# Macaron block kernel: hand-ordered start-up, shorter lag between the two score passes, and a dedicated finish for the last batch

A Trainium2 kernel in Tile, reviewed for correctness before it was run.

## The reference

~~~python
import numpy as np
import jax
import jax.numpy as jnp
def _softmax(x, axis=-1):
    return jax.nn.softmax(x, axis=axis)
def _gelu(x):
    return jax.nn.gelu(x, approximate=True)
def _silu(x):
    return jax.nn.silu(x)
def _sigmoid(x):
    return jax.nn.sigmoid(x)
def _layernorm(x, axis=-1, eps=1e-05):
    m = jnp.mean(x, axis=axis, keepdims=True)
    v = jnp.var(x, axis=axis, keepdims=True)
    return (x - m) / jnp.sqrt(v + eps)
def _scatter_add(tgt, idx, src, axis=0):
    return tgt.at[idx].add(src)
def _segment_sum(src, seg, n):
    return jax.ops.segment_sum(src, seg, n)
kernel_name = 'mk_macaron_d1_jaxref_r8_867f2d'
def setup_inputs(seed: int=0):
    np.random.seed(seed)
    _w = jnp.asarray
    def _L0_attn_setup():
        import jax, jax.numpy as jnp
        import numpy as np
        B, L, D = (2, 256, 128)
        H, HD = (16, 64)
        LD = 32
        key = jax.random.key(seed)
        ks = jax.random.split(key, 6)
        s = lambda fan_in: 1.0 / np.sqrt(fan_in)
        x_bld = jax.random.normal(ks[0], (B, L, D), dtype=jnp.float32)
        Wq = jax.random.normal(ks[1], (D, H, HD), dtype=jnp.float32) * s(D)
        Wkv_down = jax.random.normal(ks[2], (D, LD), dtype=jnp.float32) * s(D)
        Wk_up = jax.random.normal(ks[3], (LD, H, HD), dtype=jnp.float32) * s(LD)
        Wv_up = jax.random.normal(ks[4], (LD, H, HD), dtype=jnp.float32) * s(LD)
        Wout = jax.random.normal(ks[5], (H, HD, D), dtype=jnp.float32) * s(H * HD)
        return {'x_bld': x_bld, 'Wq': Wq, 'Wkv_down': Wkv_down, 'Wk_up': Wk_up, 'Wv_up': Wv_up, 'Wout': Wout}
    _L0_attn_in = _L0_attn_setup()
    def _L0_ffn_setup():
        import jax, jax.numpy as jnp
        import numpy as np
        INT4_QMAX = 7.0
        def simulate_quantize_int4(w):
            scale = jnp.max(jnp.abs(w)) / INT4_QMAX
            q = jnp.clip(jnp.round(w / scale), -8.0, 7.0)
            return q * scale
        key = jax.random.key(seed)
        k_x, k_w, k_bias, k_a, k_b = jax.random.split(key, 5)
        d_in, features, rank = (128, 128, 16)
        x = jax.random.normal(k_x, (4, 1024, d_in), dtype=jnp.float32)
        kernel = jax.random.normal(k_w, (d_in, features), dtype=jnp.float32)
        bias = jax.random.normal(k_bias, (features,), dtype=jnp.float32)
        a = jax.random.normal(k_a, (d_in, rank), dtype=jnp.float32) * (1.0 / np.sqrt(d_in))
        b = jax.random.normal(k_b, (rank, features), dtype=jnp.float32) * 0.01
        return {'x': x, 'kernel': kernel, 'bias': bias, 'a': a, 'b': b}
    _L0_ffn_in = _L0_ffn_setup()
    _d = {'L0_attn_x_bld': _L0_attn_in['x_bld'], 'L0_attn_Wq': _L0_attn_in['Wq'], 'L0_attn_Wkv_down': _L0_attn_in['Wkv_down'], 'L0_attn_Wk_up': _L0_attn_in['Wk_up'], 'L0_attn_Wv_up': _L0_attn_in['Wv_up'], 'L0_attn_Wout': _L0_attn_in['Wout'], 'L0_ffn_kernel': _L0_ffn_in['kernel'], 'L0_ffn_bias': _L0_ffn_in['bias'], 'L0_ffn_a': _L0_ffn_in['a'], 'L0_ffn_b': _L0_ffn_in['b']}
    _x0 = _d['L0_attn_x_bld']
    _d['L0_attn_x_bld'] = jax.random.normal(jax.random.fold_in(jax.random.key(seed), 1), (16, 512, 128), dtype=_x0.dtype)
    del _x0
    return _d
def reference(L0_attn_x_bld, L0_attn_Wq, L0_attn_Wkv_down, L0_attn_Wk_up, L0_attn_Wv_up, L0_attn_Wout, L0_ffn_kernel, L0_ffn_bias, L0_ffn_a, L0_ffn_b):
    def _L0_attn_ref(x_bld, Wq, Wkv_down, Wk_up, Wv_up, Wout):
        import jax, jax.numpy as jnp
        import numpy as np
        B, L, D = (2, 256, 128)
        H, HD = (16, 64)
        LD = 32
        q_blhd = jnp.einsum('bld,dhk->blhk', x_bld, Wq)
        latent_bll = jnp.einsum('bld,dc->blc', x_bld, Wkv_down)
        k_blhd = jnp.einsum('blc,chk->blhk', latent_bll, Wk_up)
        v_blhd = jnp.einsum('blc,chk->blhk', latent_bll, Wv_up)
        attn = jnp.einsum('bqhd,bkhd->bhqk', q_blhd, k_blhd) / jnp.sqrt(jnp.asarray(HD, dtype=x_bld.dtype))
        l = x_bld.shape[1]
        mask = (jnp.arange(l)[None, :] <= jnp.arange(l)[:, None])[None, None]
        neg_inf = jnp.finfo(attn.dtype).min
        attn = jax.nn.softmax(jnp.where(mask, attn, neg_inf), axis=-1)
        y_blhd = jnp.einsum('bhqk,bkhd->bqhd', attn, v_blhd)
        return jnp.einsum('bqhd,hdo->bqo', y_blhd, Wout)
    def _L0_ffn_ref(x, kernel, bias, a, b):
        import jax, jax.numpy as jnp
        import numpy as np
        INT4_QMAX = 7.0
        def simulate_quantize_int4(w):
            scale = jnp.max(jnp.abs(w)) / INT4_QMAX
            q = jnp.clip(jnp.round(w / scale), -8.0, 7.0)
            return q * scale
        w = simulate_quantize_int4(kernel)
        y = jnp.einsum('bsd,df->bsf', x, w) + bias
        lora = jnp.einsum('bsr,rf->bsf', jnp.einsum('bsd,dr->bsr', x, a), b)
        return y + lora
    x = L0_attn_x_bld
    x = x + 0.5 * _L0_ffn_ref(_layernorm(x, axis=-1), L0_ffn_kernel, L0_ffn_bias, L0_ffn_a, L0_ffn_b)
    x = x + _L0_attn_ref(_layernorm(x, axis=-1), L0_attn_Wq, L0_attn_Wkv_down, L0_attn_Wk_up, L0_attn_Wv_up, L0_attn_Wout)
    x = x + 0.5 * _L0_ffn_ref(_layernorm(x, axis=-1), L0_ffn_kernel, L0_ffn_bias, L0_ffn_a, L0_ffn_b)
    return x
_drawn_inputs = setup_inputs
def setup_inputs(seed=0):
    import zlib
    import numpy as np
    out = dict(_drawn_inputs(seed))
    spreads = {}
    factors = {'L0_ffn_a': 8.0, 'L0_ffn_b': 8.0}
    for name, (base, spread) in spreads.items():
        noise = np.random.default_rng([zlib.crc32(name.encode()), seed]).standard_normal(out[name].shape)
        drawn = base * np.exp(spread * noise) if base else spread * noise
        out[name] = jnp.asarray(drawn.astype(out[name].dtype))
    for name, factor in factors.items():
        out[name] = (out[name] * factor).astype(out[name].dtype)
    return out
~~~

## The kernel before

This version passed the check below.

~~~python
from contextlib import ExitStack
import concourse.bass as bass
import concourse.tile as tile
from concourse import bass_isa, mybir
from concourse.bass import ts
from concourse.masks import make_causal_mask, make_identity
from concourse._compat import with_exitstack
F32 = mybir.dt.float32
BF16 = mybir.dt.bfloat16
AF = mybir.ActivationFunctionType
ALU = mybir.AluOpType
AX = mybir.AxisListType
PSUM = bass.MemoryType.PSUM
P = 128
EPS = 1e-5
MASK = -1e30
ROUND = 12582912.0
@with_exitstack
def macaron_kernel(
    ctx: ExitStack,
    tc: tile.TileContext,
    x: bass.AP,
    wq_t: bass.AP,
    wkv: bass.AP,
    wk_t: bass.AP,
    wv_t: bass.AP,
    wout: bass.AP,
    ffn_w: bass.AP,
    ffn_bias: bass.AP,
    ffn_a_t: bass.AP,
    ffn_b: bass.AP,
    out: bass.AP,
):
    nc = tc.nc
    B, L, D = x.shape
    LD = wkv.shape[1]
    R = ffn_b.shape[0]
    HD = 64
    H = wq_t.shape[0] // HD
    NT = L // P
    NW = H * HD // P
    HG = P // LD
    NG = H // HG
    assert D == P and NT * P == L and L <= 512 and HG == 4 and H % HG == 0
    scale = HD**-0.5
    assert scale == 0.125
    const = ctx.enter_context(tc.tile_pool(name="const", bufs=1))
    small = ctx.enter_context(tc.tile_pool(name="small", bufs=6))
    io = ctx.enter_context(tc.tile_pool(name="io", bufs=3))
    act2 = ctx.enter_context(tc.tile_pool(name="act2", bufs=2))
    probs = ctx.enter_context(tc.tile_pool(name="probs", bufs=5))
    dram = ctx.enter_context(tc.tile_pool(name="dram", bufs=4, space=bass.MemoryType.DRAM))
    ps_x = ctx.enter_context(tc.tile_pool(name="ps_x", bufs=1, space=PSUM))
    ps_o = ctx.enter_context(tc.tile_pool(name="ps_o", bufs=1, space=PSUM))
    ps_m = ctx.enter_context(tc.tile_pool(name="ps_m", bufs=3, space=PSUM))
    nc.scalar.preload_act_table_set("natural_log_exp_and_others")
    def load_x(b):
        x_sb = io.tile([P, NT, D], F32, tag="x", name=f"x_{b}")
        nc.sync.dma_start(x_sb, x[b].rearrange("(t p) d -> p t d", p=P))
        return x_sb
    xs = {0: load_x(0)}
    w_sb = const.tile([P, D], F32, tag="w_sb", name="w_sb")
    nc.scalar.dma_start(w_sb, ffn_w)
    a_sb = const.tile([R, D], F32, tag="a_sb", name="a_sb")
    nc.scalar.dma_start(a_sb, ffn_a_t)
    b_sb = const.tile([R, D], F32, tag="b_sb", name="b_sb")
    nc.scalar.dma_start(b_sb, ffn_b)
    bias_sb = const.tile([P, D], F32, tag="bias_sb", name="bias_sb")
    nc.scalar.dma_start(bias_sb, ffn_bias.partition_broadcast(P))
    wkv_sb = const.tile([P, LD], F32, tag="wkv_sb", name="wkv_sb")
    nc.scalar.dma_start(wkv_sb, wkv)
    def load_heads(src, n, name):
        t = const.tile([P, NW, n], F32, tag=name, name=name)
        nc.sync.dma_start(t, src.rearrange("(t p) n -> p t n", p=P))
        return t
    wq_sb = load_heads(wq_t, D, "wq_sb")
    wk_sb = load_heads(wk_t, LD, "wk_sb")
    wv_sb = load_heads(wv_t, LD, "wv_sb")
    wo_sb = load_heads(wout, D, "wo_sb")
    ident = const.tile([P, P], F32, tag="ident", name="ident")
    make_identity(nc, ident)
    ident_b = const.tile([P, P], BF16, tag="ident_b", name="ident_b")
    nc.vector.tensor_copy(ident_b, ident)
    mask_w = const.tile([P, NT, P], BF16, tag="mask_w", name="mask_w")
    nc.gpsimd.memset(mask_w, 0.0)
    for h in range(HG):
        rows = slice(h * LD, (h + 1) * LD)
        nc.gpsimd.affine_select(
            mask_w[rows, :, :], mask_w[rows, :, :], pattern=[[-LD, NT], [1, P]],
            compare_op=ALU.is_ge, fill=MASK, base=0, channel_multiplier=-1,
        )
    eye_b = const.tile([P, LD], BF16, tag="eye_b", name="eye_b")
    for h in range(HG):
        rows = slice(h * LD, (h + 1) * LD)
        nc.vector.tensor_copy(eye_b[rows, :], ident[rows, ts(h, LD)])
    eye2_b = const.tile([P, 2, LD], BF16, tag="eye2_b", name="eye2_b")
    for k in range(2):
        nc.vector.tensor_copy(eye2_b[:, k, :], eye_b)
    ones_b = const.tile([P, P], BF16, tag="ones_b", name="ones_b")
    nc.vector.memset(ones_b, 1.0)
    ones_f = const.tile([P, LD], F32, tag="ones_f", name="ones_f")
    nc.vector.memset(ones_f, 1.0)
    terms = []
    for k in range(2):
        t3 = const.tile([P, NT, P], BF16, tag=f"terms{k}", name=f"terms{k}")
        nc.vector.memset(t3, 0.0)
        terms.append(t3)
    seven = const.tile([P, 1], F32, tag="seven", name="seven")
    nc.vector.memset(seven, 7.0)
    def split(v, n, name):
        c = const.tile([P, n], F32, tag=f"{name}_c", name=f"{name}_c")
        hi = const.tile([P, n], F32, tag=f"{name}_hi", name=f"{name}_hi")
        lo = const.tile([P, n], F32, tag=f"{name}_lo", name=f"{name}_lo")
        nc.vector.tensor_scalar(c, v, 4097.0, None, ALU.mult)
        nc.vector.tensor_tensor(hi, c, v, ALU.subtract)
        nc.vector.tensor_tensor(hi, c, hi, ALU.subtract)
        nc.vector.tensor_tensor(lo, v, hi, ALU.subtract)
        return hi, lo
    def divide(num, den, n, name):
        rden = const.tile([P, 1], F32, tag=f"{name}_r", name=f"{name}_r")
        nc.vector.reciprocal(rden, den)
        nden = const.tile([P, 1], F32, tag=f"{name}_n", name=f"{name}_n")
        nc.vector.tensor_scalar(nden, den, -1.0, None, ALU.mult)
        q = const.tile([P, n], F32, tag=f"{name}_q", name=f"{name}_q")
        nc.vector.tensor_scalar(q, num, rden, None, ALU.mult)
        q_hi, q_lo = split(q, n, f"{name}_sq")
        d_hi, d_lo = split(nden, 1, f"{name}_sd")
        rest = const.tile([P, n], F32, tag=f"{name}_e", name=f"{name}_e")
        nc.vector.scalar_tensor_tensor(rest, q_hi, d_hi, num, ALU.mult, ALU.add)
        nc.vector.scalar_tensor_tensor(rest, q_hi, d_lo, rest, ALU.mult, ALU.add)
        nc.vector.scalar_tensor_tensor(rest, q_lo, d_hi, rest, ALU.mult, ALU.add)
        nc.vector.scalar_tensor_tensor(rest, q_lo, d_lo, rest, ALU.mult, ALU.add)
        nc.vector.scalar_tensor_tensor(q, rest, rden, q, ALU.mult, ALU.add)
        return q
    wmax = const.tile([P, 1], F32, tag="wmax", name="wmax")
    nc.vector.tensor_reduce(wmax, w_sb, AX.X, ALU.max, apply_absolute_value=True)
    wmax_all = const.tile([P, 1], F32, tag="wmax_all", name="wmax_all")
    nc.gpsimd.partition_all_reduce(wmax_all, wmax, P, bass_isa.ReduceOp.max)
    qscale = divide(wmax_all, seven, 1, "qs")
    quant = divide(w_sb, qscale, D, "qw")
    nc.vector.tensor_scalar(quant, quant, ROUND, -ROUND, ALU.add, ALU.add)
    nc.vector.tensor_scalar(quant, quant, 7.0, -8.0, ALU.min, ALU.max)
    ab = ps_m.tile([P, 512], F32, tag="m", name="ab")
    nc.tensor.matmul(ab[:, :D], lhsT=a_sb, rhs=b_sb, start=True, stop=True)
    w_eff = const.tile([P, D], F32, tag="w_eff", name="w_eff")
    nc.vector.tensor_scalar(quant, quant, qscale, None, ALU.mult)
    nc.vector.tensor_tensor(w_eff, ab[:, :D], quant, ALU.add)
    nc.vector.tensor_scalar(w_eff, w_eff, 0.5, None, ALU.mult)
    nc.vector.tensor_scalar(bias_sb, bias_sb, 0.5, None, ALU.mult)
    wqk = const.tile([P, NW, 2, LD], F32, tag="wqk", name="wqk")
    acc = ps_x.tile([P, 2, 512], F32, tag="sx", name="wqk_ps")
    for t in range(NW):
        for r in range(2):
            rows = slice(r * HD, (r + 1) * HD)
            nc.tensor.matmul(
                acc[:, r, ts(t, LD)], lhsT=wq_sb[rows, t, :], rhs=wk_sb[rows, t, :],
                start=True, stop=True,
            )
    for r in range(2):
        nc.vector.tensor_scalar(
            wqk[:, :, r, :],
            acc[:, r, : NW * LD].rearrange("p (t c) -> p t c", c=LD),
            scale, None, ALU.mult,
        )
    wqk_flat = wqk.rearrange("p t r c -> p (t r c)")
    wvo = const.tile([P, NG, D], F32, tag="wvo", name="wvo")
    acc = ps_x.tile([P, 2, 512], F32, tag="tx", name="wvo_ps")
    for g in range(NG):
        for j in range(HG):
            t, r = divmod(g * HG + j, 2)
            rows = slice(r * HD, (r + 1) * HD)
            nc.tensor.matmul(
                acc[ts(j, LD), r, ts(g, D)], lhsT=wv_sb[rows, t, :], rhs=wo_sb[rows, t, :],
                start=True, stop=True,
            )
    for j in range(HG):
        nc.vector.tensor_copy(
            wvo[ts(j, LD), :, :],
            acc[ts(j, LD), j % 2, : NG * D].rearrange("p (g d) -> p g d", d=D),
        )
    wkv4 = const.tile([P, HG, LD], F32, tag="wkv4", name="wkv4")
    for j in range(HG):
        nc.vector.tensor_copy(wkv4[:, j, :], wkv_sb)
    wkv4_flat = wkv4.rearrange("p j c -> p (j c)")
    bias_bc = bias_sb.unsqueeze(1).to_broadcast([P, NT, D])
    def ln_stats(src, name, st, blocks):
        if "stats" not in st:
            st["stats"] = small.tile([P, NT, nc.vector.BN_STATS_DIM], F32, tag="stats", name=f"st_{name}")
            st["mv"] = small.tile([P, NT, 2], F32, tag="mv", name=f"mv_{name}")
        for t in blocks:
            nc.vector.bn_stats(st["stats"][:, t, :], src[:, t, :])
        for t in blocks:
            nc.vector.bn_aggr(st["mv"][:, t, :], st["stats"][:, t, :])
        if blocks[-1] == NT - 1:
            st["v"] = small.tile([P, NT], F32, tag="v", name=f"v_{name}")
            nc.gpsimd.tensor_scalar(st["v"], st["mv"][:, :, 1], EPS, 1.0, ALU.add, ALU.mult)
    def ln_rstd(name, st):
        v = st["v"]
        y = st["y"] = small.tile([P, NT], F32, tag="y", name=f"y_{name}")
        nc.scalar.activation(y, v, AF.Ln)
        nc.scalar.activation(y, y, AF.Exp, scale=-0.5)
        e = small.tile([P, NT], F32, tag="e", name=f"e_{name}")
        nc.gpsimd.tensor_tensor(e, y, y, ALU.mult)
        nc.gpsimd.tensor_tensor(e, e, v, ALU.mult)
        nc.gpsimd.tensor_scalar(e, e, -0.5, 1.5, ALU.mult, ALU.add)
        nc.gpsimd.tensor_tensor(y, y, e, ALU.mult)
    def ln_apply(src, name, st):
        xn = st["xn"] = act2.tile([P, NT, D], F32, tag="xn", name=f"xn_{name}")
        for t in range(NT):
            nc.vector.tensor_scalar(
                xn[:, t, :], src[:, t, :], st["mv"][:, t, 0:1], st["y"][:, t : t + 1],
                ALU.subtract, ALU.mult,
            )
    def ln_turn(name, st, tag):
        tp = ps_m.tile([P, 512], F32, tag="m", name=f"tp_{name}")
        for t in range(NT):
            nc.tensor.transpose(tp[:, ts(t, P)], st["xn"][:, t, :], ident)
        xnt = st["t"] = act2.tile([P, L], F32, tag=tag, name=f"{tag}_{name}")
        nc.scalar.copy(xnt, tp[:, :L])
    def ffn(xnt, src, name, tag, bufs):
        xb = act2.tile([P, NT, D], F32, tag="xb", name=f"xb_{name}")
        nc.gpsimd.tensor_tensor(xb, src, bias_bc, ALU.add)
        fp = ps_m.tile([P, NT, D], F32, tag="m", name=f"fp_{name}")
        for t in range(NT):
            nc.tensor.matmul(fp[:, t, :], lhsT=xnt[:, ts(t, P)], rhs=w_eff, start=True, stop=True)
        dst = io.tile([P, NT, D], F32, tag=tag, name=f"{tag}_{name}", bufs=bufs)
        nc.vector.tensor_tensor(dst, fp, xb, ALU.add)
        return dst
    def front(b, st):
        x_sb = xs.pop(b)
        if b + 1 < B:
            xs[b + 1] = load_x(b + 1)
        na, nb = f"a{b}", f"b{b}"
        a, c = {}, {}
        ln_stats(x_sb, na, a, (0, 1))
        yield
        ln_stats(x_sb, na, a, (2, 3))
        yield
        ln_rstd(na, a)
        yield
        ln_apply(x_sb, na, a)
        yield
        ln_turn(na, a, "xnt")
        yield
        yield
        x1 = st["x1"] = ffn(a["t"], x_sb, na, "x1", 6)
        yield
        ln_stats(x1, nb, c, (0, 1))
        yield
        ln_stats(x1, nb, c, (2, 3))
        yield
        ln_rstd(nb, c)
        yield
        ln_apply(x1, nb, c)
        yield
        yield
        ln_turn(nb, c, "xnt_b")
        xnt = c["t"]
        yield
        yield
        mp = ps_m.tile([P, 512], F32, tag="m", name=f"kt_ps_{b}")
        nc.tensor.matmul(mp[:, :L], lhsT=wkv4_flat, rhs=xnt, start=True, stop=True)
        kt = st["kt"] = act2.tile([P, L], F32, tag="kt", name=f"kt_{b}", bufs=3)
        nc.vector.tensor_copy(kt, mp[:, :L])
        yield
        yield
        mp = ps_m.tile([P, NT, LD], F32, tag="m", name=f"lat_ps_{b}")
        for t in range(NT):
            nc.tensor.matmul(mp[:, t, :], lhsT=xnt[:, ts(t, P)], rhs=wkv_sb, start=True, stop=True)
        lat = st["lat"] = act2.tile([P, NT, LD], F32, tag="lat", name=f"lat_{b}", bufs=3)
        nc.vector.tensor_copy(lat, mp)
        yield
        yield
        qt = st["qt"] = act2.tile([P, NG, L], F32, tag="qt", name=f"qt_{b}", bufs=3)
        for g in range(NG):
            mp = ps_m.tile([P, 512], F32, tag="m", name=f"qt_ps_{b}_{g}")
            nc.tensor.matmul(mp[:, :L], lhsT=wqk_flat[:, ts(g, P)], rhs=xnt, start=True, stop=True)
            nc.scalar.copy(qt[:, g, :], mp[:, :L])
            yield
            yield
    def tail(b, st):
        yp = ps_m.tile([P, NT, D], F32, tag="m", name=f"yp_{b}")
        for t in range(NT):
            for g in range(NG):
                nc.tensor.matmul(
                    yp[:, t, :], lhsT=st["ot"][:, g, ts(t, P)], rhs=wvo[:, g, :],
                    start=(g == 0), stop=(g == NG - 1),
                )
            if t < NT - 1:
                yield
                yield
                if t == 0:
                    yield
                    yield
        x2 = io.tile([P, NT, D], F32, tag="x2", name=f"x2_{b}")
        nc.vector.tensor_tensor(x2, yp, st["x1"], ALU.add)
        yield
        c, nm = {}, f"c{b}"
        ln_stats(x2, nm, c, (0, 1))
        yield
        ln_stats(x2, nm, c, (2, 3))
        yield
        ln_rstd(nm, c)
        yield
        ln_apply(x2, nm, c)
        yield
        yield
        yield
        yield
        ln_turn(nm, c, "xnt_c")
        yield
        yield
        yield
        yield
        x3 = ffn(c["t"], x2, nm, "x3", 3)
        nc.sync.dma_start(out[b].rearrange("(t p) d -> p t d", p=P), x3)
        yield
    S_CHUNKS = (((1, 0), (0, 256)), ((3, 0),), ((2, 0),))
    T_CHUNKS = (((0, 0, 256, 0), (1, 128, 128, 256)), ((0, 256, 256, 0), (1, 256, 256, 256)),
                ((2, 256, 256, 0), (3, 384, 128, 256)))
    T_COLS = (384, 512, 384)
    def s_parts(sc, st, g, c, pair):
        small_, large = [], []
        for s in range(NT):
            for k in range(2):
                h = 2 * pair + k
                rows = ts(h, LD)
                if c == 0:
                    dst = sc[:, k, 128:384].rearrange("p (u n) -> p u n", u=2)[:, :, ts(s, LD)]
                    eye = eye2_b[rows, :, :]
                else:
                    d = S_CHUNKS[c][0][0] * P
                    dst = sc[:, k, d + s * LD : d + (s + 1) * LD]
                    eye = eye_b[rows, :]
                small_.append((dst, mask_w[rows, s, :], eye, s == 0, False))
        for i, col in S_CHUNKS[c]:
            for k0 in range(0, (i + 1) * P, 256):
                n = min(256, (i + 1) * P - k0)
                for k in range(2):
                    rows = ts(2 * pair + k, LD)
                    large.append((sc[:, k, col + k0 : col + k0 + n], st["qt"][rows, g, ts(i, P)],
                                  st["kt"][rows, k0 : k0 + n], False, True))
        return small_, large
    def t_parts(sc, st, g, c, pair):
        small_, large = [], []
        for n_, (j, q0, n, col) in enumerate(T_CHUNKS[c]):
            for k in range(2):
                h = 2 * pair + k
                small_.append((sc[:, k, col : col + n], ones_b[h * LD : h * LD + 3, :],
                               st["rows", g][h * LD : h * LD + 3, q0 : q0 + n], n_ == 0, False))
            for k in range(2):
                rows = ts(2 * pair + k, LD)
                large.append((sc[:, k, col : col + n], st["kt"][rows, ts(j, P)],
                              st["qt"][rows, g, q0 : q0 + n], False, True))
        return small_, large
    def burst(s_unit, t_unit):
        lists = []
        if t_unit:
            st, g, c, pair = t_unit
            tx = ps_x.tile([P, 2, 512], F32, tag="tx", name=f"tx_{st['b']}_{g}_{c}_{pair}")
            lists.append(t_parts(tx, *t_unit))
        if s_unit:
            st, g, c, pair = s_unit
            sx = ps_x.tile([P, 2, 512], F32, tag="sx", name=f"sx_{st['b']}_{g}_{c}_{pair}")
            lists.append(s_parts(sx, *s_unit))
        for kind in range(2):
            seqs = [x[kind] for x in lists]
            for i in range(0, max(map(len, seqs), default=0), 2):
                for seq in seqs:
                    for dst, w, mv, first, last in seq[i : i + 2]:
                        nc.tensor.matmul(dst, lhsT=w, rhs=mv, start=first, stop=last, skip_group_check=True)
        if s_unit:
            st, g, c, pair = s_unit
            if ("nmax", g) not in st:
                st["nmax", g] = small.tile([P, NT, HG], F32, tag="nmax", name=f"nmax_{st['b']}_{g}")
            for i, col in S_CHUNKS[c]:
                nc.vector.tensor_reduce(
                    st["nmax", g][:, i, ts(pair, 2)], sx[:, :, col : col + (i + 1) * P], AX.X, ALU.max,
                    negate=True,
                )
        if t_unit:
            st, g, c, pair = t_unit
            if pair == 0:
                st["pt", g, c] = probs.tile([P, HG, 512], F32, tag="pt", name=f"pt_{st['b']}_{g}_{c}")
            pt = st["pt", g, c][:, ts(pair, 2), :]
            n = T_COLS[c]
            nc.scalar.activation(pt[:, :, :n], tx[:, :, :n], AF.Exp)
            if c != 1:
                diag = pt.rearrange("p h (u n) -> p h u n", u=2)[:, :, :, :P]
                nc.gpsimd.affine_select(
                    diag, diag, pattern=[[0, 2], [0, 2], [1, P]], compare_op=ALU.is_ge, fill=0.0,
                    base=0, channel_multiplier=-1,
                )
    def maxima(st, g, k):
        t3 = terms[k].rearrange("p i (h c) -> p i h c", c=LD)
        left = st["nmax", g]
        for r in range(3):
            nc.gpsimd.tensor_copy(t3[:, :, :, r], left)
            if r < 2:
                rest = small.tile([P, NT, HG], F32, tag=f"rest{r}", name=f"rest{r}_{st['b']}_{g}")
                nc.gpsimd.tensor_tensor(rest, left, t3[:, :, :, r], ALU.subtract)
                left = rest
    def maxima_t(st, g, k):
        tp = ps_m.tile([P, NT, P], BF16, tag="m", name=f"mt_{st['b']}_{g}")
        for i in range(NT):
            nc.tensor.transpose(tp[:, i, :], terms[k][:, i, :], ident_b)
        rows = st["rows", g] = act2.tile([P, NT * P], BF16, tag="rows", name=f"rows_{st['b']}_{g}", bufs=3)
        nc.scalar.copy(rows, tp.rearrange("p i q -> p (i q)"))
    def values(st, g, c):
        half = 0 if c == 0 else 1
        if c < 2:
            st["o_ps"] = ps_o.tile([P, 512], F32, tag="o", name=f"o_{st['b']}_{g}_{half}")
        o_ps, pt = st["o_ps"], st["pt", g, c]
        for n_, (j, q0, n, col) in enumerate(T_CHUNKS[c]):
            q = q0 - 256 * half
            for what in range(2):
                w = ones_f if what else st["lat"][:, j, :]
                for h in range(HG):
                    nc.tensor.matmul(
                        o_ps[ts(h, LD), 256 * what + q : 256 * what + q + n], lhsT=w,
                        rhs=pt[:, h, col : col + n], start=(c < 2 and n_ == 0 and not what),
                        stop=(c != 1 and n_ == 1), skip_group_check=True,
                    )
        if c == 1:
            return
        if half == 0:
            st["osb", g] = act2.tile([P, 2, 512], F32, tag="osb", name=f"osb_{st['b']}_{g}", bufs=4)
        nc.scalar.copy(st["osb", g][:, half, :], o_ps)
        if half:
            sums = dram.tile([HG, 2, 256], F32, tag="sums", name=f"sums_{st['b']}_{g}")
            for h in range(HG):
                nc.sync.dma_start(sums[h : h + 1], st["osb", g][h * LD : h * LD + 1, :, 256:])
            st["sums", g] = small.tile([P, HG * L // P], F32, tag="sum", name=f"sum_{st['b']}_{g}")
            nc.sync.dma_start(st["sums", g], sums.rearrange("h u n -> (h u n)").rearrange("(p n) -> p n", p=P))
    def reciprocals(st, g):
        rec = small.tile([P, HG * L // P], F32, tag="rec", name=f"rec_{st['b']}_{g}")
        nc.vector.reciprocal(rec, st["sums", g])
        recs = dram.tile([HG, L], F32, tag="recs", name=f"recs_{st['b']}_{g}")
        nc.sync.dma_start(recs.rearrange("h n -> (h n)").rearrange("(p n) -> p n", p=P), rec)
        rb = st["rb", g] = act2.tile([P, L], F32, tag="rb", name=f"rb_{st['b']}_{g}", bufs=3)
        for h in range(HG):
            nc.sync.dma_start(rb[ts(h, LD), :], recs[h : h + 1, :].partition_broadcast(LD))
    def normalise(st, g):
        if g == 0:
            st["ot"] = act2.tile([P, NG, L], F32, tag="ot", name=f"ot_{st['b']}")
        nc.gpsimd.tensor_tensor(
            st["ot"][:, g, :].rearrange("p (u n) -> p u n", u=2), st["osb", g][:, :, :256],
            st["rb", g].rearrange("p (u n) -> p u n", u=2), ALU.mult,
        )
    ctx.enter_context(tc.manual_schedule())
    states = [{"b": b} for b in range(B)]
    groups = [(states[b], g) for b in range(B) for g in range(NG)]
    N = len(groups)
    STEPS = 6
    LAG = 2
    for _ in front(0, states[0]):
        pass
    def at(n):
        return groups[n] if 0 <= n < N else None
    fronts, tails = [], []
    def advance(gens):
        for x in list(gens):
            if next(x, "done") == "done":
                gens.remove(x)
    WINDOW = NG * STEPS
    for step in range((N + LAG + 2) * STEPS):
        slot, r = divmod(step, STEPS)
        s_at, t_at = at(slot), at(slot - LAG)
        c = r // 2
        pair = r % 2
        burst((*s_at, c, 1 - pair) if s_at else None, (*t_at, c, pair) if t_at else None)
        w, phase = divmod(step, WINDOW)
        if phase == WINDOW - 4 and w + 2 < B or step == 0 and B > 1:
            b = w + 2 if step else 1
            fronts.append(front(b, states[b]))
        if phase == 0 and 0 <= w - 2 < B:
            tails.append(tail(w - 2, states[w - 2]))
        m_at = at(slot - 1)
        if m_at and r == 0:
            maxima(*m_at, slot % 2)
        if m_at and r == 2:
            maxima_t(*m_at, slot % 2)
        if r == 1 and at(slot - LAG - 1):
            values(*at(slot - LAG - 1), 2)
        if r == 0 and at(slot - LAG - 2):
            reciprocals(*at(slot - LAG - 2))
        if r == 4 and at(slot - LAG - 2):
            normalise(*at(slot - LAG - 2))
        if t_at and r in (3, 5):
            values(*t_at, r // 2 - 1)
        advance(fronts)
        advance(tails)
    for x in tails:
        for _ in x:
            pass
    for b in range(w - 1, B):
        for _ in tail(b, states[b]):
            pass
def kernel(
    L0_attn_x_bld, L0_attn_Wq, L0_attn_Wkv_down, L0_attn_Wk_up, L0_attn_Wv_up, L0_attn_Wout,
    L0_ffn_kernel, L0_ffn_bias, L0_ffn_a, L0_ffn_b,
):
    import numpy as np
    import concourse.bacc as bacc
    from concourse.bass_utils import run_bass_kernel_spmd
    def heads_first(w):
        w = np.asarray(w)
        return w.reshape(w.shape[0], -1).T
    wout = np.asarray(L0_attn_Wout)
    bias = np.asarray(L0_ffn_bias)
    ins = {
        "x": L0_attn_x_bld,
        "wq_t": heads_first(L0_attn_Wq),
        "wkv": L0_attn_Wkv_down,
        "wk_t": heads_first(L0_attn_Wk_up),
        "wv_t": heads_first(L0_attn_Wv_up),
        "wout": wout.reshape(-1, wout.shape[2]),
        "ffn_w": L0_ffn_kernel,
        "ffn_bias": bias.reshape(1, -1),
        "ffn_a_t": np.asarray(L0_ffn_a).T,
        "ffn_b": L0_ffn_b,
    }
    nc = bacc.Bacc("TRN2", target_bir_lowering=False, num_devices=1)
    arrays, args = {}, []
    for name, a in ins.items():
        a = np.ascontiguousarray(a)
        arrays[f"in_{name}_dram"] = a
        args.append(
            nc.dram_tensor(f"in_{name}_dram", a.shape, mybir.dt.from_np(a.dtype), kind="ExternalInput").ap()
        )
    shape = arrays["in_x_dram"].shape
    args.append(nc.dram_tensor("out_0_dram", shape, F32, kind="ExternalOutput").ap())
    with tile.TileContext(nc) as tc:
        macaron_kernel(tc, *args)
    r = run_bass_kernel_spmd(nc, [arrays], core_ids=[0])
    return r.results[0]["out_0_dram"]
~~~

## The change

The change puts the whole kernel under the manual schedule and interleaves weight preparation with the first batch's front half. Dummy matmuls keep the TensorE clock up while that preparation runs. The second score pass now trails the first by ten steps instead of twelve, and idle PSUM tags are borrowed when only one pass is active. At the end, the last two head groups normalise straight out of PSUM, and `last_tail` projects each group as it becomes ready, so the output leaves sooner.

~~~diff
--- before.py
+++ after.py
@@ -52,8 +52,9 @@
     dram = ctx.enter_context(tc.tile_pool(name="dram", bufs=4, space=bass.MemoryType.DRAM))
     ps_x = ctx.enter_context(tc.tile_pool(name="ps_x", bufs=1, space=PSUM))
     ps_o = ctx.enter_context(tc.tile_pool(name="ps_o", bufs=1, space=PSUM))
     ps_m = ctx.enter_context(tc.tile_pool(name="ps_m", bufs=3, space=PSUM))
+    ctx.enter_context(tc.manual_schedule())
     nc.scalar.preload_act_table_set("natural_log_exp_and_others")
     def load_x(b):
         x_sb = io.tile([P, NT, D], F32, tag="x", name=f"x_{b}")
         nc.sync.dma_start(x_sb, x[b].rearrange("(t p) d -> p t d", p=P))
@@ -74,40 +75,44 @@
         nc.sync.dma_start(t, src.rearrange("(t p) n -> p t n", p=P))
         return t
     wq_sb = load_heads(wq_t, D, "wq_sb")
     wk_sb = load_heads(wk_t, LD, "wk_sb")
+    xs[1] = load_x(1)
     wv_sb = load_heads(wv_t, LD, "wv_sb")
     wo_sb = load_heads(wout, D, "wo_sb")
     ident = const.tile([P, P], F32, tag="ident", name="ident")
     make_identity(nc, ident)
+    ones_b = const.tile([P, P], BF16, tag="ones_b", name="ones_b")
+    nc.vector.memset(ones_b, 1.0)
+    ones_f = const.tile([P, P], F32, tag="ones_f", name="ones_f")
+    nc.vector.memset(ones_f, 1.0)
+    terms = []
+    for k in range(2):
+        t3 = const.tile([P, NT, P], BF16, tag=f"terms{k}", name=f"terms{k}")
+        nc.vector.memset(t3, 0.0)
+        terms.append(t3)
     ident_b = const.tile([P, P], BF16, tag="ident_b", name="ident_b")
     nc.vector.tensor_copy(ident_b, ident)
-    mask_w = const.tile([P, NT, P], BF16, tag="mask_w", name="mask_w")
-    nc.gpsimd.memset(mask_w, 0.0)
-    for h in range(HG):
-        rows = slice(h * LD, (h + 1) * LD)
-        nc.gpsimd.affine_select(
-            mask_w[rows, :, :], mask_w[rows, :, :], pattern=[[-LD, NT], [1, P]],
-            compare_op=ALU.is_ge, fill=MASK, base=0, channel_multiplier=-1,
-        )
     eye_b = const.tile([P, LD], BF16, tag="eye_b", name="eye_b")
     for h in range(HG):
         rows = slice(h * LD, (h + 1) * LD)
         nc.vector.tensor_copy(eye_b[rows, :], ident[rows, ts(h, LD)])
     eye2_b = const.tile([P, 2, LD], BF16, tag="eye2_b", name="eye2_b")
     for k in range(2):
         nc.vector.tensor_copy(eye2_b[:, k, :], eye_b)
-    ones_b = const.tile([P, P], BF16, tag="ones_b", name="ones_b")
-    nc.vector.memset(ones_b, 1.0)
-    ones_f = const.tile([P, LD], F32, tag="ones_f", name="ones_f")
-    nc.vector.memset(ones_f, 1.0)
-    terms = []
-    for k in range(2):
-        t3 = const.tile([P, NT, P], BF16, tag=f"terms{k}", name=f"terms{k}")
-        nc.vector.memset(t3, 0.0)
-        terms.append(t3)
-    seven = const.tile([P, 1], F32, tag="seven", name="seven")
-    nc.vector.memset(seven, 7.0)
+    mask_w = const.tile([P, NT, P], BF16, tag="mask_w", name="mask_w")
+    nc.gpsimd.memset(mask_w, 0.0)
+    def masks():
+        for h in range(HG):
+            rows = slice(h * LD, (h + 1) * LD)
+            nc.gpsimd.affine_select(
+                mask_w[rows, :, :], mask_w[rows, :, :], pattern=[[-LD, NT], [1, P]],
+                compare_op=ALU.is_ge, fill=MASK, base=0, channel_multiplier=-1,
+            )
+    idle = ps_o.tile([P, 512], F32, tag="o", name="idle")
+    def keep_clock(n):
+        for _ in range(n):
+            nc.tensor.matmul(idle[:, :P], lhsT=ident, rhs=ident, start=True, stop=True)
     def split(v, n, name):
         c = const.tile([P, n], F32, tag=f"{name}_c", name=f"{name}_c")
         hi = const.tile([P, n], F32, tag=f"{name}_hi", name=f"{name}_hi")
         lo = const.tile([P, n], F32, tag=f"{name}_lo", name=f"{name}_lo")
@@ -115,74 +120,91 @@
         nc.vector.tensor_tensor(hi, c, v, ALU.subtract)
         nc.vector.tensor_tensor(hi, c, hi, ALU.subtract)
         nc.vector.tensor_tensor(lo, v, hi, ALU.subtract)
         return hi, lo
-    def divide(num, den, n, name):
+    def divisor(den, name):
         rden = const.tile([P, 1], F32, tag=f"{name}_r", name=f"{name}_r")
         nc.vector.reciprocal(rden, den)
         nden = const.tile([P, 1], F32, tag=f"{name}_n", name=f"{name}_n")
         nc.vector.tensor_scalar(nden, den, -1.0, None, ALU.mult)
+        return (rden, *split(nden, 1, f"{name}_sd"))
+    def divide(num, den, n, name):
+        rden, d_hi, d_lo = den
         q = const.tile([P, n], F32, tag=f"{name}_q", name=f"{name}_q")
         nc.vector.tensor_scalar(q, num, rden, None, ALU.mult)
         q_hi, q_lo = split(q, n, f"{name}_sq")
-        d_hi, d_lo = split(nden, 1, f"{name}_sd")
         rest = const.tile([P, n], F32, tag=f"{name}_e", name=f"{name}_e")
         nc.vector.scalar_tensor_tensor(rest, q_hi, d_hi, num, ALU.mult, ALU.add)
         nc.vector.scalar_tensor_tensor(rest, q_hi, d_lo, rest, ALU.mult, ALU.add)
         nc.vector.scalar_tensor_tensor(rest, q_lo, d_hi, rest, ALU.mult, ALU.add)
         nc.vector.scalar_tensor_tensor(rest, q_lo, d_lo, rest, ALU.mult, ALU.add)
         nc.vector.scalar_tensor_tensor(q, rest, rden, q, ALU.mult, ALU.add)
         return q
-    wmax = const.tile([P, 1], F32, tag="wmax", name="wmax")
-    nc.vector.tensor_reduce(wmax, w_sb, AX.X, ALU.max, apply_absolute_value=True)
-    wmax_all = const.tile([P, 1], F32, tag="wmax_all", name="wmax_all")
-    nc.gpsimd.partition_all_reduce(wmax_all, wmax, P, bass_isa.ReduceOp.max)
-    qscale = divide(wmax_all, seven, 1, "qs")
-    quant = divide(w_sb, qscale, D, "qw")
-    nc.vector.tensor_scalar(quant, quant, ROUND, -ROUND, ALU.add, ALU.add)
-    nc.vector.tensor_scalar(quant, quant, 7.0, -8.0, ALU.min, ALU.max)
-    ab = ps_m.tile([P, 512], F32, tag="m", name="ab")
-    nc.tensor.matmul(ab[:, :D], lhsT=a_sb, rhs=b_sb, start=True, stop=True)
+    seven = const.tile([P, 1], F32, tag="seven", name="seven")
+    nc.vector.memset(seven, 7.0)
+    seven = divisor(seven, "qs")
     w_eff = const.tile([P, D], F32, tag="w_eff", name="w_eff")
-    nc.vector.tensor_scalar(quant, quant, qscale, None, ALU.mult)
-    nc.vector.tensor_tensor(w_eff, ab[:, :D], quant, ALU.add)
-    nc.vector.tensor_scalar(w_eff, w_eff, 0.5, None, ALU.mult)
-    nc.vector.tensor_scalar(bias_sb, bias_sb, 0.5, None, ALU.mult)
+    def largest_weight():
+        wmax = const.tile([P, 1], F32, tag="wmax", name="wmax")
+        nc.vector.tensor_reduce(wmax, w_sb, AX.X, ALU.max, apply_absolute_value=True)
+        tp = ps_m.tile([P, 512], F32, tag="m", name="wmax_t")
+        nc.tensor.transpose(tp[:1, :P], wmax, ident)
+        top = const.tile([1, 1], F32, tag="wtop", name="wtop")
+        nc.vector.tensor_reduce(top, tp[:1, :P], AX.X, ALU.max)
+        row = const.tile([1, P], F32, tag="wrow", name="wrow")
+        nc.vector.tensor_scalar(row, ones_f[:1, :], top, None, ALU.mult)
+        tp = ps_m.tile([P, 512], F32, tag="m", name="wrow_t")
+        nc.tensor.transpose(tp[:, :1], row, ident[:1, :1])
+        wmax_all = const.tile([P, 1], F32, tag="wmax_all", name="wmax_all")
+        nc.vector.tensor_copy(wmax_all, tp[:, :1])
+        return wmax_all
+    def quantised(qscale, ab):
+        quant = divide(w_sb, divisor(qscale, "qw"), D, "qw")
+        nc.vector.tensor_scalar(quant, quant, ROUND, -ROUND, ALU.add, ALU.add)
+        nc.vector.tensor_scalar(quant, quant, 7.0, -8.0, ALU.min, ALU.max)
+        nc.vector.tensor_scalar(quant, quant, qscale, None, ALU.mult)
+        nc.vector.tensor_tensor(w_eff, ab[:, :D], quant, ALU.add)
+        nc.vector.tensor_scalar(w_eff, w_eff, 0.5, None, ALU.mult)
     wqk = const.tile([P, NW, 2, LD], F32, tag="wqk", name="wqk")
-    acc = ps_x.tile([P, 2, 512], F32, tag="sx", name="wqk_ps")
-    for t in range(NW):
+    wqk_flat = wqk.rearrange("p t r c -> p (t r c)")
+    wqk_ps = ps_x.tile([P, 2, 512], F32, tag="sx", name="wqk_ps")
+    def query_weights():
+        for t in range(NW):
+            for r in range(2):
+                rows = slice(r * HD, (r + 1) * HD)
+                nc.tensor.matmul(
+                    wqk_ps[:, r, ts(t, LD)], lhsT=wq_sb[rows, t, :], rhs=wk_sb[rows, t, :],
+                    start=True, stop=True,
+                )
+    def query_weights_out():
         for r in range(2):
-            rows = slice(r * HD, (r + 1) * HD)
-            nc.tensor.matmul(
-                acc[:, r, ts(t, LD)], lhsT=wq_sb[rows, t, :], rhs=wk_sb[rows, t, :],
-                start=True, stop=True,
+            nc.vector.tensor_scalar(
+                wqk[:, :, r, :],
+                wqk_ps[:, r, : NW * LD].rearrange("p (t c) -> p t c", c=LD),
+                scale, None, ALU.mult,
             )
-    for r in range(2):
-        nc.vector.tensor_scalar(
-            wqk[:, :, r, :],
-            acc[:, r, : NW * LD].rearrange("p (t c) -> p t c", c=LD),
-            scale, None, ALU.mult,
-        )
-    wqk_flat = wqk.rearrange("p t r c -> p (t r c)")
     wvo = const.tile([P, NG, D], F32, tag="wvo", name="wvo")
-    acc = ps_x.tile([P, 2, 512], F32, tag="tx", name="wvo_ps")
-    for g in range(NG):
+    def value_weights():
+        acc = [ps_m.tile([P, 512], F32, tag="m", name=f"wvo_ps{r}") for r in range(2)]
+        for g in range(NG):
+            for j in range(HG):
+                t, r = divmod(g * HG + j, 2)
+                rows = slice(r * HD, (r + 1) * HD)
+                nc.tensor.matmul(
+                    acc[r][ts(j, LD), ts(g, D)], lhsT=wv_sb[rows, t, :], rhs=wo_sb[rows, t, :],
+                    start=True, stop=True,
+                )
         for j in range(HG):
-            t, r = divmod(g * HG + j, 2)
-            rows = slice(r * HD, (r + 1) * HD)
-            nc.tensor.matmul(
-                acc[ts(j, LD), r, ts(g, D)], lhsT=wv_sb[rows, t, :], rhs=wo_sb[rows, t, :],
-                start=True, stop=True,
+            nc.vector.tensor_copy(
+                wvo[ts(j, LD), :, :],
+                acc[j % 2][ts(j, LD), : NG * D].rearrange("p (g d) -> p g d", d=D),
             )
-    for j in range(HG):
-        nc.vector.tensor_copy(
-            wvo[ts(j, LD), :, :],
-            acc[ts(j, LD), j % 2, : NG * D].rearrange("p (g d) -> p g d", d=D),
-        )
+            yield
     wkv4 = const.tile([P, HG, LD], F32, tag="wkv4", name="wkv4")
-    for j in range(HG):
-        nc.vector.tensor_copy(wkv4[:, j, :], wkv_sb)
     wkv4_flat = wkv4.rearrange("p j c -> p (j c)")
+    def latent_weights():
+        for j in range(HG):
+            nc.vector.tensor_copy(wkv4[:, j, :], wkv_sb)
     bias_bc = bias_sb.unsqueeze(1).to_broadcast([P, NT, D])
     def ln_stats(src, name, st, blocks):
         if "stats" not in st:
             st["stats"] = small.tile([P, NT, nc.vector.BN_STATS_DIM], F32, tag="stats", name=f"st_{name}")
@@ -227,10 +249,10 @@
         nc.vector.tensor_tensor(dst, fp, xb, ALU.add)
         return dst
     def front(b, st):
         x_sb = xs.pop(b)
-        if b + 1 < B:
-            xs[b + 1] = load_x(b + 1)
+        if b + 2 < B:
+            xs[b + 2] = load_x(b + 2)
         na, nb = f"a{b}", f"b{b}"
         a, c = {}, {}
         ln_stats(x_sb, na, a, (0, 1))
         yield
@@ -314,9 +336,9 @@
         yield
         x3 = ffn(c["t"], x2, nm, "x3", 3)
         nc.sync.dma_start(out[b].rearrange("(t p) d -> p t d", p=P), x3)
         yield
-    S_CHUNKS = (((1, 0), (0, 256)), ((3, 0),), ((2, 0),))
+    S_CHUNKS = (((3, 0),), ((1, 0), (0, 256)), ((2, 0),))
     T_CHUNKS = (((0, 0, 256, 0), (1, 128, 128, 256)), ((0, 256, 256, 0), (1, 256, 256, 256)),
                 ((2, 256, 256, 0), (3, 384, 128, 256)))
     T_COLS = (384, 512, 384)
     def s_parts(sc, st, g, c, pair):
@@ -324,9 +346,9 @@
         for s in range(NT):
             for k in range(2):
                 h = 2 * pair + k
                 rows = ts(h, LD)
-                if c == 0:
+                if len(S_CHUNKS[c]) == 2:
                     dst = sc[:, k, 128:384].rearrange("p (u n) -> p u n", u=2)[:, :, ts(s, LD)]
                     eye = eye2_b[rows, :, :]
                 else:
                     d = S_CHUNKS[c][0][0] * P
@@ -352,17 +374,22 @@
                 rows = ts(2 * pair + k, LD)
                 large.append((sc[:, k, col : col + n], st["kt"][rows, ts(j, P)],
                               st["qt"][rows, g, q0 : q0 + n], False, True))
         return small_, large
-    def burst(s_unit, t_unit):
+    def burst(s_unit, t_unit, odd):
         lists = []
+        s_tag, t_tag = "sx", "tx"
+        if odd and not t_unit:
+            s_tag = "tx"
+        if odd and not s_unit:
+            t_tag = "sx"
         if t_unit:
             st, g, c, pair = t_unit
-            tx = ps_x.tile([P, 2, 512], F32, tag="tx", name=f"tx_{st['b']}_{g}_{c}_{pair}")
+            tx = ps_x.tile([P, 2, 512], F32, tag=t_tag, name=f"tx_{st['b']}_{g}_{c}_{pair}")
             lists.append(t_parts(tx, *t_unit))
         if s_unit:
             st, g, c, pair = s_unit
-            sx = ps_x.tile([P, 2, 512], F32, tag="sx", name=f"sx_{st['b']}_{g}_{c}_{pair}")
+            sx = ps_x.tile([P, 2, 512], F32, tag=s_tag, name=f"sx_{st['b']}_{g}_{c}_{pair}")
             lists.append(s_parts(sx, *s_unit))
         for kind in range(2):
             seqs = [x[kind] for x in lists]
             for i in range(0, max(map(len, seqs), default=0), 2):
@@ -413,16 +440,19 @@
         o_ps, pt = st["o_ps"], st["pt", g, c]
         for n_, (j, q0, n, col) in enumerate(T_CHUNKS[c]):
             q = q0 - 256 * half
             for what in range(2):
-                w = ones_f if what else st["lat"][:, j, :]
+                w = ones_f[:, :LD] if what else st["lat"][:, j, :]
                 for h in range(HG):
                     nc.tensor.matmul(
                         o_ps[ts(h, LD), 256 * what + q : 256 * what + q + n], lhsT=w,
                         rhs=pt[:, h, col : col + n], start=(c < 2 and n_ == 0 and not what),
                         stop=(c != 1 and n_ == 1), skip_group_check=True,
                     )
         if c == 1:
+            return
+        if direct(st, g):
+            outputs(st, g, half)
             return
         if half == 0:
             st["osb", g] = act2.tile([P, 2, 512], F32, tag="osb", name=f"osb_{st['b']}_{g}", bufs=4)
         nc.scalar.copy(st["osb", g][:, half, :], o_ps)
@@ -431,8 +461,18 @@
             for h in range(HG):
                 nc.sync.dma_start(sums[h : h + 1], st["osb", g][h * LD : h * LD + 1, :, 256:])
             st["sums", g] = small.tile([P, HG * L // P], F32, tag="sum", name=f"sum_{st['b']}_{g}")
             nc.sync.dma_start(st["sums", g], sums.rearrange("h u n -> (h u n)").rearrange("(p n) -> p n", p=P))
+    def direct(st, g):
+        return st["b"] == B - 1 and g >= NG - 2
+    def outputs(st, g, half):
+        rec = act2.tile([P, 256], F32, tag="late", name=f"late_{g}_{half}")
+        nc.vector.reciprocal(rec, st["o_ps"][:, 256:])
+        nc.vector.tensor_tensor(turned(st)[:, g, ts(half, 256)], st["o_ps"][:, :256], rec, ALU.mult)
+    def turned(st):
+        if "ot" not in st:
+            st["ot"] = act2.tile([P, NG, L], F32, tag="ot", name=f"ot_{st['b']}")
+        return st["ot"]
     def reciprocals(st, g):
         rec = small.tile([P, HG * L // P], F32, tag="rec", name=f"rec_{st['b']}_{g}")
         nc.vector.reciprocal(rec, st["sums", g])
         recs = dram.tile([HG, L], F32, tag="recs", name=f"recs_{st['b']}_{g}")
@@ -440,21 +480,87 @@
         rb = st["rb", g] = act2.tile([P, L], F32, tag="rb", name=f"rb_{st['b']}_{g}", bufs=3)
         for h in range(HG):
             nc.sync.dma_start(rb[ts(h, LD), :], recs[h : h + 1, :].partition_broadcast(LD))
     def normalise(st, g):
-        if g == 0:
-            st["ot"] = act2.tile([P, NG, L], F32, tag="ot", name=f"ot_{st['b']}")
         nc.gpsimd.tensor_tensor(
-            st["ot"][:, g, :].rearrange("p (u n) -> p u n", u=2), st["osb", g][:, :, :256],
+            turned(st)[:, g, :].rearrange("p (u n) -> p u n", u=2), st["osb", g][:, :, :256],
             st["rb", g].rearrange("p (u n) -> p u n", u=2), ALU.mult,
         )
-    ctx.enter_context(tc.manual_schedule())
+    def last_tail(st):
+        b = st["b"]
+        yp = ps_m.tile([P, NT, D], F32, tag="m", name=f"yp_{b}")
+        def project(g):
+            for t in range(NT):
+                nc.tensor.matmul(
+                    yp[:, t, :], lhsT=st["ot"][:, g, ts(t, P)], rhs=wvo[:, g, :],
+                    start=(g == 0 and t == 0), stop=(g == NG - 1), skip_group_check=True,
+                )
+        for g in range(NG - 1):
+            project(g)
+            yield
+        project(NG - 1)
+        x2 = io.tile([P, NT, D], F32, tag="x2", name=f"x2_{b}")
+        stats = small.tile([P, NT, nc.vector.BN_STATS_DIM], F32, tag="stats", name=f"st_c{b}")
+        mv = small.tile([P, NT, 2], F32, tag="mv", name=f"mv_c{b}")
+        nc.vector.tensor_tensor(x2, yp, st["x1"], ALU.add)
+        for t in range(NT):
+            nc.vector.bn_stats(stats[:, t, :], x2[:, t, :])
+        for t in range(NT):
+            nc.vector.bn_aggr(mv[:, t, :], stats[:, t, :])
+        v, y, e = (small.tile([P, NT], F32, tag=k, name=f"{k}_c{b}") for k in "vye")
+        nc.vector.tensor_scalar(v, mv[:, :, 1], EPS, 1.0, ALU.add, ALU.mult)
+        nc.scalar.activation(y, v, AF.Ln)
+        nc.scalar.activation(y, y, AF.Exp, scale=-0.5)
+        nc.vector.tensor_tensor(e, y, y, ALU.mult)
+        nc.vector.tensor_tensor(e, e, v, ALU.mult)
+        nc.vector.tensor_scalar(e, e, -0.5, 1.5, ALU.mult, ALU.add)
+        nc.vector.tensor_tensor(y, y, e, ALU.mult)
+        xn = act2.tile([P, NT, D], F32, tag="xn", name=f"xn_c{b}")
+        xnt = act2.tile([P, NT, P], F32, tag="xnt_c", name=f"xnt_c_c{b}")
+        tps = [ps_m.tile([P, 2, P], F32, tag="m", name=f"tp_c{b}_{u}") for u in range(2)]
+        fp = ps_o.tile([P, NT, D], F32, tag="o", name=f"fp_c{b}")
+        x3 = io.tile([P, NT, D], F32, tag="x3", name=f"x3_c{b}")
+        for t in range(NT):
+            nc.vector.tensor_scalar(xn[:, t, :], x2[:, t, :], mv[:, t, 0:1], y[:, t : t + 1], ALU.subtract, ALU.mult)
+        nc.vector.tensor_tensor(x2, x2, bias_bc, ALU.add)
+        for t in range(NT):
+            nc.tensor.transpose(tps[t // 2][:, t % 2, :], xn[:, t, :], ident)
+        for u in range(2):
+            nc.scalar.copy(xnt[:, ts(u, 2), :], tps[u])
+        for t in range(NT):
+            nc.tensor.matmul(fp[:, t, :], lhsT=xnt[:, t, :], rhs=w_eff, start=True, stop=True)
+        for u in range(2):
+            nc.vector.tensor_tensor(x3[:, ts(u, 2), :], fp[:, ts(u, 2), :], x2[:, ts(u, 2), :], ALU.add)
+            queue = nc.scalar if u else nc.sync
+            queue.dma_start(out[b].rearrange("(t p) d -> p t d", p=P)[:, ts(u, 2), :], x3[:, ts(u, 2), :])
+        yield
     states = [{"b": b} for b in range(B)]
     groups = [(states[b], g) for b in range(B) for g in range(NG)]
     N = len(groups)
     STEPS = 6
-    LAG = 2
-    for _ in front(0, states[0]):
+    LAG = 10
+    first = front(0, states[0])
+    keep_clock(14)
+    next(first)
+    next(first)
+    next(first)
+    wmax_all = largest_weight()
+    qscale = divide(wmax_all, seven, 1, "qs")
+    query_weights()
+    next(first)
+    next(first)
+    masks()
+    ab = ps_m.tile([P, 512], F32, tag="m", name="ab")
+    nc.tensor.matmul(ab[:, :D], lhsT=a_sb, rhs=b_sb, start=True, stop=True)
+    nc.vector.tensor_scalar(bias_sb, bias_sb, 0.5, None, ALU.mult)
+    quantised(qscale, ab)
+    keep_clock(10)
+    next(first)
+    query_weights_out()
+    latent_weights()
+    next(first)
+    keep_clock(14)
+    for _ in first:
         pass
     def at(n):
         return groups[n] if 0 <= n < N else None
     fronts, tails = [], []
@@ -462,40 +568,46 @@
         for x in list(gens):
             if next(x, "done") == "done":
                 gens.remove(x)
     WINDOW = NG * STEPS
-    for step in range((N + LAG + 2) * STEPS):
+    LAST = N * STEPS + LAG
+    for step in range(LAST + 2):
         slot, r = divmod(step, STEPS)
-        s_at, t_at = at(slot), at(slot - LAG)
-        c = r // 2
+        t_slot, t_r = divmod(step - LAG, STEPS)
+        s_at, t_at = at(slot), at(t_slot)
         pair = r % 2
-        burst((*s_at, c, 1 - pair) if s_at else None, (*t_at, c, pair) if t_at else None)
+        if s_at or t_at:
+            burst((*s_at, r // 2, 1 - pair) if s_at else None, (*t_at, t_r // 2, pair) if t_at else None, pair)
         w, phase = divmod(step, WINDOW)
         if phase == WINDOW - 4 and w + 2 < B or step == 0 and B > 1:
             b = w + 2 if step else 1
             fronts.append(front(b, states[b]))
-        if phase == 0 and 0 <= w - 2 < B:
+        if step == 2 * STEPS:
+            fronts.append(value_weights())
+        if phase == 0 and 0 <= w - 2 < B - 1:
             tails.append(tail(w - 2, states[w - 2]))
         m_at = at(slot - 1)
         if m_at and r == 0:
             maxima(*m_at, slot % 2)
         if m_at and r == 2:
             maxima_t(*m_at, slot % 2)
-        if r == 1 and at(slot - LAG - 1):
-            values(*at(slot - LAG - 1), 2)
-        if r == 0 and at(slot - LAG - 2):
-            reciprocals(*at(slot - LAG - 2))
-        if r == 4 and at(slot - LAG - 2):
-            normalise(*at(slot - LAG - 2))
-        if t_at and r in (3, 5):
-            values(*t_at, r // 2 - 1)
+        p_at = at(t_slot - 1)
+        if t_r == 1 and p_at:
+            values(*p_at, 2)
+        if t_r == 0 and at(t_slot - 2) and not direct(*at(t_slot - 2)):
+            reciprocals(*at(t_slot - 2))
+        if t_r == 4 and at(t_slot - 2) and not direct(*at(t_slot - 2)):
+            normalise(*at(t_slot - 2))
+        if t_at and t_r in (3, 5):
+            values(*t_at, t_r // 2 - 1)
         advance(fronts)
         advance(tails)
+        if not s_at:
+            advance(tails)
+        if step == LAST - 2:
+            tails.append(last_tail(states[B - 1]))
     for x in tails:
         for _ in x:
-            pass
-    for b in range(w - 1, B):
-        for _ in tail(b, states[b]):
             pass
 def kernel(
     L0_attn_x_bld, L0_attn_Wq, L0_attn_Wkv_down, L0_attn_Wk_up, L0_attn_Wv_up, L0_attn_Wout,
     L0_ffn_kernel, L0_ffn_bias, L0_ffn_a, L0_ffn_b,
~~~

## The check

The check is the build for the chip, then a run in the instruction-level simulator with its race detector on. The run must end, and the outputs must be finite and agree with the reference within bounds. The ways it can end:

A. it passes
B. a data race: two accesses to the same memory (SBUF, PSUM or DRAM) that nothing orders, a PSUM bank conflict among them
C. a semaphore race: a wait that different increments can meet, or an increment or clear that is not ordered with a wait and can change what the wait sees
D. deadlock or hang: instructions wait on each other for ever, whether the build finds the cycle, the simulator stops, or the run times out
E. NaN or inf turns up in an output or on the way
F. wrong values: finite, but they differ from the reference by more than the check allows
G. a read of memory that was never written or still holds another tile's data, or an access out of bounds
H. the build refuses the kernel: no space, an operand or instruction that the hardware rules do not allow, or a check of the builder such as low-precision accumulation
I. the chip stops the program with an error

## The review, before the run

**Start-up.** `front(0)` is advanced by hand. Its seventh `next` runs `ffn`, after `quantised` has written `w_eff` and after `bias_sb` is halved. `query_weights_out()` and `latent_weights()` precede the remaining projections. Safe.

**Maximum by transpose.** `tp[:1, :P]` from `[P,1]`, then `tp[:, :1]` from `[1,P]` with `ident[:1, :1]`. The shapes agree, and each PSUM tile is read before its slot is needed again.

**x prefetch.** Tag `x` has three slots. `front(b)` loads `x_{b+2}` after `x_{b-1}` was consumed. Safe.

**`value_weights`.** It holds two of three `m` slots over steps 12–15. Other `m` users then fill and drain within one `next`, so one slot suffices. `wvo` is first read at step 48.

**Lag.** Group n's second pass starts at slot n+1, r=4, and `maxima_t` ran at r=2 of that slot. `normalise` for a batch's last group falls at step 24b+44, before its tail at 24b+48. `ot_15` reuses the slot of `ot_13`, whose tail finished long before. Safe.

**S_CHUNKS reorder.** The test is now `len(S_CHUNKS[c]) == 2`, and the reductions use the same table. Safe.

**`yp` in `last_tail`.** Only `g == 0 and t == 0` has start. By the Trainium skill's PSUM page, that clears the bits of the whole bank; the other columns overwrite once and then add. Safe.

**The end of the loop deserves the least trust.** N=64 and LAG=10, so `LAST` = 394 and the loop ends at step 395.

- Step 393: `t_slot`=63, `t_r`=5. `values(63, 1)` allocates the last attention tile, `o_15_3_1`, in `ps_o`, tag `o`, `bufs=1`.
- Step 394: `t_slot`=64, `t_r`=0. No `values` call.
- Step 395: `t_r`=1. `values(*p_at, 2)` adds the rest into that tile, and `outputs` writes `ot[:, 3, 256:512]` from it.

`last_tail` is appended at the end of step 392 (`if step == LAST - 2`). From step 384 on `s_at` is None, so `advance(tails)` runs twice per step. Step 393 therefore runs `project(0)` and `project(1)`. Step 394 runs `project(2)`, and then the fourth `next` runs `project(NG - 1)` and everything after it. That is one step before the last values exist.

There are two consequences.

1. `fp = ps_o.tile([P, NT, D], F32, tag="o", ...)` is first written at step 394. The only `o` slot still belongs to `o_15_3_1`, whose last accessors are the step-395 matmuls and the DVE reads in `outputs`. Under `manual_schedule()`, TensorE has the `fp` matmuls ahead of those `values` matmuls. `fp` waits for the release, and the release waits for matmuls queued behind `fp`. VectorE is circular too: the `x3` adds wait for `fp` and sit ahead of `outputs`. Slot deadlocks are found at build.

2. Independently, `project(3)` reads `ot[:, 3, 256:512]` before `outputs` writes it. Those bytes still belong to `ot_13`. If the build let `values` move ahead of `fp`, the simulator would refuse this read.

Appending at `LAST - 1` would put `project(3)` after `values` in step 395, and both problems would go away.

**Other late checks.** `yp_14` is released at step 388, so the two `tps` tiles have slots. `normalise(61)` runs at step 392, before `project(1)`. Group 62's halves land at steps 385 and 389, before `project(2)`.

The slot cycle arises at build, before any simulated read. The remaining doubt is whether the manual schedule holds TensorE strictly to written order.

Chances: A 4%, B 2%, C 1%, D 63%, E 3%, F 3%, G 19%, H 4%, I 1%.

Forecast: D

## The result

The version deadlocked.

~~~text
DeadlockException: Deadlock detected!
Tile fp_c15_18044 (needed by I-18057, InstMatmult from kernel.py::530) is waiting for a slot of tag 'o' of pool 'ps_o' (bufs=1); all of that tag's slots are held by o_15_3_1_17974.
If the tiles on a line above must be live at the same time, raise bufs= for their tag or give some of them another tag.
  line 645, in kernel: with tile.TileContext(nc) as tc:
~~~

## The repair

A later version passed the same check. Against the failing version:

~~~diff
--- before.py
+++ after.py
@@ -184,20 +184,19 @@
             )
     wvo = const.tile([P, NG, D], F32, tag="wvo", name="wvo")
     def value_weights():
-        acc = [ps_m.tile([P, 512], F32, tag="m", name=f"wvo_ps{r}") for r in range(2)]
-        for g in range(NG):
-            for j in range(HG):
-                t, r = divmod(g * HG + j, 2)
-                rows = slice(r * HD, (r + 1) * HD)
-                nc.tensor.matmul(
-                    acc[r][ts(j, LD), ts(g, D)], lhsT=wv_sb[rows, t, :], rhs=wo_sb[rows, t, :],
-                    start=True, stop=True,
+        for r in range(2):
+            rows = slice(r * HD, (r + 1) * HD)
+            acc = ps_m.tile([P, 512], F32, tag="m", name=f"wvo_ps{r}")
+            for g in range(NG):
+                for j in range(r, HG, 2):
+                    nc.tensor.matmul(
+                        acc[ts(j, LD), ts(g, D)], lhsT=wv_sb[rows, (g * HG + j) // 2, :],
+                        rhs=wo_sb[rows, (g * HG + j) // 2, :], start=True, stop=True,
+                    )
+            for j in range(r, HG, 2):
+                nc.vector.tensor_copy(
+                    wvo[ts(j, LD), :, :], acc[ts(j, LD), : NG * D].rearrange("p (g d) -> p g d", d=D)
                 )
-        for j in range(HG):
-            nc.vector.tensor_copy(
-                wvo[ts(j, LD), :, :],
-                acc[j % 2][ts(j, LD), : NG * D].rearrange("p (g d) -> p g d", d=D),
-            )
             yield
     wkv4 = const.tile([P, HG, LD], F32, tag="wkv4", name="wkv4")
     wkv4_flat = wkv4.rearrange("p j c -> p (j c)")
@@ -603,7 +602,7 @@
         advance(tails)
         if not s_at:
             advance(tails)
-        if step == LAST - 2:
+        if step == LAST - 1:
             tails.append(last_tail(states[B - 1]))
     for x in tails:
         for _ in x:
~~~

## Which parts matter

Each of these was run through the same check:

- only the part of the repair at lines 187 to 200 (from `acc = [ps_m.tile([P, 512], F32, tag="m", name=f"wvo_ps{r}") for r in r`) of the failing version: deadlocked, as before
- only the part of the repair at lines 606 to 606 (from `if step == LAST - 2:`) of the failing version: passed the check

## Why

The fault is where the last batch's finish is placed. The line is `if step == LAST - 2:`, followed by `tails.append(last_tail(states[B - 1]))`.

**When the generator runs**

- N is 16 × 4 = 64 and `LAG = 10`, so `LAST` is 394 and the loop runs steps 0 to 395.
- The append comes at the end of step 392, after that step's advances.
- From step 384 on, `s_at` is None, so `advance(tails)` runs twice per step.
- `last_tail` yields after `project(0)`, `project(1)` and `project(2)`. Its fourth `next` runs `project(NG - 1)` and everything after it, including the `fp` matmuls.
- Step 393 therefore takes two `next` calls and step 394 takes the other two. `fp` is first written in step 394.

**When the attention tile is finished**

- Step 393 has `t_slot` 63 and `t_r` 5. `values(63, 1)` creates `o_15_3_1` in `ps_o`, tag `o`, and writes it.
- Step 394 has `t_r` 0 and makes no `values` call.
- Step 395 has `t_r` 1. `values(*p_at, 2)` adds the last products into that tile, and `outputs` reads it on VectorE.

**The cycle.** In code order the holder `o_15_3_1` is first written (393), then the waiter `fp_c15` wants the same slot (394), and then come the holder's last accessors (395). `ps_o` has `bufs=1`. The slot is released only after all accessors of `o_15_3_1`. Under `manual_schedule()` the step-395 matmuls stand behind the `fp` matmuls on TensorE. The `x3` adds, which need `fp`, likewise stand ahead of `outputs` on VectorE. So `fp` waits for the release, and the release waits for work queued behind `fp`. The message names exactly this pair: `fp_c15_18044` waiting, `o_15_3_1_17974` holding.

**The repair.** Changing the condition to `LAST - 1` appends at the end of step 393. Step 394 then runs `project(0)` and `project(1)`. Step 395 first runs `values` and `outputs`, and only afterwards `project(2)`, `project(3)` and `fp`. Every accessor of the holder now precedes the waiter. This line alone passed the check.

It is a cure. It also puts `project(3)` after the write of `ot[:, 3, 256:512]` that it needs. In the failing order `project(3)` would read that half one step too early.

The other half of the repair rewrites `value_weights` to use one `m` tile at a time instead of two. It did not touch this fault: alone it deadlocked as before, and the failing form of `value_weights` passes once the append is moved.

The tool's general advice, more buffers or another tag, would not have been enough. The PSUM pools already take 4 + 1 + 3 = 8 banks, which leaves no room for a second `o` slot. Another tag would have left the early read of `ot` in place (not run).

The evidence does not show what the early `ot` read would have produced, because the build stopped first. Nor does it show whether the same code would deadlock without `manual_schedule()`.

## On a chip

No program reached the simulator or a chip, because the build stopped. By the code, instructions emitted in this order would leave TensorE waiting for a slot freed only by work behind it; the Trainium skill's page "Debugging Trainium Hangs" lists unsatisfiable semaphore waits among the causes of a hang. With the slot conflict alone removed, `project(3)` would still read half of `ot[:, 3]` before it is written, so rows 256 to 511 of the last batch would be computed from stale bytes; this rests on the code only.

## The review in hindsight

The review named the letter, the waiter, the holder and the line. The deciding step was counting `next` calls: two per step once `s_at` is None, so the fourth lands in step 394, while `values(*p_at, 2)` runs in step 395. Setting that against `bufs=1` of `ps_o` gave the cycle, and its proposed `LAST - 1` is the change that later passed alone.

One check was thin. For the `m` slots at the end it cited only that `yp_14` is released at step 388. It did not count the later `m` tiles of batch 14's tail, `tp_c14` and `fp_c14`. By the same counting, batch 14's last `ffn` falls in the first advance of step 394, beside `yp_15` and just before the two `tps` tiles. Those slots hold up because `fp_c14` is drained within its own `next`.

It left one doubt open: whether the manual schedule keeps TensorE to written order. The deadlock agrees with that reading.

## What to carry to other kernels

When generators are interleaved with a step loop under a manual schedule, count the `next` calls per step and write down the step in which each tile is first written and last used. For a tag with `bufs=1`, check that every accessor of the old tile comes before the first write of the new one in code order. Before following a tool's advice to add a buffer or a tag, check whether the code placed with the late tile also reads data not yet produced; if it does, the order is wrong and more space would not mend it.
